# A change to a kernel

A Trainium2 kernel in raw Bass. Each change is traced through the code before it is run; then its result is given, and at the end why.

## The inputs

The reference program's inputs, by name, type and shape:

~~~text
x: float32 [6250, 128]
src: int32 [106250]
dst: int32 [106250]
edge_type_4: int32 [106250]
edge_weight: float32 [106250]
L0_gnn_W: float32 [128, 128]
L0_gnn_b: float32 [128]
L1_gnn_W1: float32 [4, 256, 128]
L1_gnn_b1: float32 [4, 128]
L1_gnn_W2: float32 [4, 128, 128]
L1_gnn_b2: float32 [4, 128]
L1_gnn_W_ih: float32 [384, 128]
L1_gnn_W_hh: float32 [384, 128]
L1_gnn_b_ih: float32 [384]
L1_gnn_b_hh: float32 [384]
~~~

## The kernel

This version passes the check below. Parts that the changes do not touch are left out, as marked.

~~~python
from contextlib import ExitStack
import numpy as np
import concourse.bass as bass
from concourse import mybir
from concourse.alu_op_type import AluOpType as ALU
F32 = mybir.dt.float32
BF16 = mybir.dt.bfloat16
I32 = mybir.dt.int32
U8 = mybir.dt.uint8
ACT = mybir.ActivationFunctionType
AX = mybir.AxisListType.X
P = 128
WIN = 32
GT = 4
PR = 2
GP = GT // PR
NG = 4
UT = GT * NG
CW = 125
# ... lines 20 to 23 left out
def gnn_program(nc, x, src, dst, etype, eweight, W0, b0, W1, b1, W2, b2, Wih, Whh, bih, bhh, out):
    N, D = x.shape
    E = src.shape[0]
    T = W1.shape[0]
    KEYS = WIN * T
    NCH = N // CW
    NTILE = -(-E // P)
    NB = -(-NTILE // UT)
    NT = NB * UT
    NBLK = 4
    PB = NT // PR // NBLK
    NCOL = NT + UT
    NW = -(-N // WIN)
    NPAD = NW * WIN
# ... lines 38 to 55 left out
    with ExitStack() as ctx:
        def sb(name, shape, dt=F32):
            return ctx.enter_context(nc.sbuf_tensor(name, shape, dt))
        def sem(name):
            return ctx.enter_context(nc.semaphore(name))
        xs = sb("xs", [P, NCH + 1, D + T + 1])
        accs = sb("accs", [P, NPAD * T])
# ... lines 63 to 77 left out
        src4_t = sb("src4_t", [P, NCOL], I32)
# ... lines 79 to 93 left out
        ident = sb("ident", [P, P])
# ... lines 95 to 99 left out
        w2 = sb("w2", [P, T, D])
        b2s = sb("b2s", [T, D])
        wih = sb("wih", [P, 3, D])
        whh = sb("whh", [P, 3, D])
        b1r = sb("b1r", [P, T * D])
        bg = sb("bg", [P, 6])
        brz = sb("brz", [P, 2])
        G = sb("G", [P, NG, GT, D])
        rowno = sb("rowno", [P, 2, UT], I32)
        hot = sb("hot", [P, NG, GT, KEYS])
# ... lines 110 to 112 left out
        rows = sb("rows", [P, 2, GT, D])
# ... lines 114 to 124 left out
        h1b = sb("h1b", [P, 3, CW])
# ... lines 126 to 144 left out
        cntb = sb("cntb", [T + 1, 2, CW])
        g_cnt = cntb[:, 0, :]
        NGRP = NT // GT
        R0, R1 = 6, 10
        FW = D + T + 1
        HR = 4
        TO = NBLK * PR
        NPAIR = NCH // 2
        NOCT = NT // (NBLK * PR)
# ... lines 154 to 172 left out
        class ByRow:
            def __init__(self, name, tiles, rows_of, numbers, ahead=None):
                self.tiles, self.rows_of, self.numbers = tiles, rows_of, numbers
                self.sem = ahead.sem if ahead else [sem(f"s_rows_{name}_{q}") for q in range(2)]
                self.known = ahead.known if ahead else sem(f"s_numbers_{name}")
# ... lines 178 to 184 left out
            def here(self, j):
                return self.sent[j % 2] + 16 * sum(self.size(i) for i in range(j % 2, j + 1, 2))
        def spread(n, first, steps, per_step, unit, t, taken=()):
# ... lines 188 to 206 left out
        rows_act1 = ByRow("act", spread(15, 2, 196, 1, GT, GT - 1, [k // GT for k, _ in rows_sp1.tiles]),
                          lambda j: w1a[:, 2 + j % 2, :], w1b[0:1, 2:4, :].rearrange("p a d -> p (a d)").bitcast(I32), rows_act0)
        alone0, alone1 = ({k: (rows, j) for rows in who for j, (k, _) in enumerate(rows.tiles)}
                          for who in ((rows_sp0, rows_act0), (rows_sp1, rows_act1)))
        assert NTILE == NT - 1 and NTILE % GT == 3 and len({k // GT for k in alone1}) == len(alone1) == 26 and len(alone0) == 27
        def gathered0(o, h):
            return 16 * sum(o_ * TO + t not in alone0 and o_ * TO + t < NTILE
                            for o_ in range(o % R0, o + 1, R0) for t in range(h * GT, (h + 1) * GT))
        def gathered1(g):
            return 16 * sum(g_ * GT + t not in alone1 and g_ * GT + t < NTILE for g_ in range(g % R1, g + 1, R1) for t in range(GT))
# ... lines 217 to 233 left out
        def slot1(k):
            if k < NG:
                return G[:, k]
            if k < 2 * NG:
                return edge0[:, (k - NG) * GT * D:(k - NG + 1) * GT * D].rearrange("p (t d) -> p t d", d=D)
            return g_more[:, k - 2 * NG]
        stf = st[:, :, :].rearrange("p a b -> p (a b)")
        gru = stf[:, 0:5 * CW].rearrange("p (a b) -> p a b", a=5)
        o_st = stf[:, 2 * T * D:2 * T * D + D]
        pb = [ctx.enter_context(nc.psum_tensor(f"bank{i}", [P, 512], F32)) for i in range(8)]
        s = {n: sem("s_" + n) for n in (
# ... lines 245 to 254 left out
        s_x = [sem(f"s_x{i}") for i in range(NPC)]
        s_g0 = [[sem(f"s_gather0_{q}_{h}") for h in range(2)] for q in range(R0)]
        s_t = [sem(f"s_t{i}") for i in range(len(T_PIECES))]
        s_g1 = [sem(f"s_gather1_{q}") for q in range(R1)]
        s_xl = [sem(f"s_xrows{q}") for q in range(2)]
        s_k = [sem(f"s_keys{q}") for q in range(2)]
        s_ld = [sem(f"s_ld{q}") for q in range(3)]
        s_q = [sem(f"s_qwin{q}") for q in range(NG)]
        class Steps:
            def __init__(self, key, names, ahead=1):
                self.sem, self.names, self.m, self.ahead = s[key], names.split(), len(names.split()), ahead
            def start(self, eng):
                eng.sem_inc(self.sem, self.ahead * self.m)
            def at(self, name, c, back=0):
                return c * self.m + ((self.ahead - back) * self.m + self.names.index(name) + 1)
            def wait(self, eng, name, c, back=0):
                eng.wait_ge(self.sem, self.at(name, c, back))
            def done(self, ins):
                ins.then_inc(self.sem, 1)
# ... lines 274 to 300 left out
        SUM_BANK = (0, 2, 3, 6)
# ... lines 302 to 317 left out
        def sp_bases(eng):
            eng.wait_ge(s["prep"], 5)
            with nc.allow_non_contiguous_dma(reason="one column of 104 numbers"):
                eng.dma_start(base_tab[0:NT // PR].rearrange("(p g) -> p g", p=PB), base_i[:, 0:NBLK]).then_inc(s["baseout"], 16)
                eng.dma_start(base_tab[NT // PR:].rearrange("(p a) -> p a", a=1), base_i[:, NBLK:]).then_inc(s["baseout"], 16)
        def sp_weights(eng):
# ... lines 324 to 326 left out
            eng.dma_start(b2s[:, :], b2).then_inc(s["w12_in"], 16)
# ... lines 328 to 353 left out
        def rows0_part(eng, rows, j, a, b):
# ... lines 355 to 359 left out
            for r in range(a, b):
                if r % BATCH == 0:
                    rows.held[:] = row_values(eng, rows, j, r, (N - 1) * ROW)
                eng.dma_start(row_bytes(rows, j, r), h0_bytes[bass.ds(rows.held[r % BATCH], ROW)].rearrange("(a d) -> a d", a=1)).then_inc(rows.sem[j % 2], 16)
        def rows1(eng, rows, step):
            for j, a, b in rows.at.get(step, ()):
                rows1_part(eng, rows, j, a, b)
        def rows1_part(eng, rows, j, a, b):
            if a == 0:
                eng.wait_ge(rows.known, 16 * (rows.loads + j + 1))
                row_numbers(eng, rows, j + 1, place_tab1)
                if j >= 2:
                    eng.wait_ge(s["sum1"], rows.tiles[j - 2][0] // GT + 1)
            for r in range(a, b):
                if r % BATCH == 0:
                    rows.held[:] = row_values(eng, rows, j, r, (N * T - 1) * ROW)
                eng.dma_start(row_bytes(rows, j, r), p_bytes[bass.ds(rows.held[r % BATCH], ROW)].rearrange("(a d) -> a d", a=1)).then_inc(rows.sem[j % 2], 16)
        def sp_x(eng):
            for h in range(2):
                eng.wait_ge(s_g0[0][h], 16 * GT)
# ... lines 380 to 383 left out
            for a, b in PIECES:
                for h in HALVES:
                    eng.dma_start(xs[h, a:b, 0:D], x_mod[h, a:b, :]).then_inc(s["x_again"], 16)
# ... lines 387 to 398 left out
        def act_w0(eng):
            eng.wait_ge(s["w0_in"], 17)
            eng.activation(w0t[:, :], pb[2][:, 0:D], ACT.Copy).then_inc(s["w0_set"], 1)
        def act_weights(eng):
# ... lines 403 to 405 left out
            eng.activation(bg[:, :], pb[3][:, 384:390], ACT.Copy).then_inc(s["sets"], 1)
        def act_turned(eng, ks):
            for k in ks:
# ... lines 409 to 412 left out
                eng.activation(hot_rows[:, k % 4, 0:n * CW], pb[k % 2][:, 0:n * CW], ACT.Relu).then_inc(s["tab_c"], 1)
        def act_float(eng, k, a, a_i):
            eng.wait_ge(s[k], EDGES_IN)
            eng.activation(a, a_i, ACT.Copy).then_inc(s["floats"], 1)
# ... lines 417 to 432 left out
        def act_row_numbers(eng):
            eng.activation(src_i, src_a, ACT.Copy, scale=float(ROW)).then_inc(s["row_no"], 1)
            eng.wait_ge(s["keys_in"], 1)
            eng.activation(typ_i, src4_a, ACT.Copy, scale=float(ROW)).then_inc(s["row_no"], 1)
        def act_wrap(eng, to, copied):
            eng.wait_ge(s["preC"], copied)
            eng.activation(to[:, NT:], to[:, 0:UT], ACT.Copy).then_inc(s["wrap"], 1)
        def pe_prologue(eng):
# ... lines 441 to 446 left out
            eng.transpose(pb[2][:, 0:D], w_raw[:, 0, :], ident[:, :]).then_inc(s["w0_in"], 1)
# ... lines 448 to 473 left out
        def pe_weights(eng):
# ... lines 475 to 479 left out
            eng.transpose(pb[3][:, 384:390], bg_raw, ident[0:6, 0:6]).then_inc(s["wT"], 1)
# ... lines 481 to 507 left out
        def pool_sums(eng):
            eng.memset(xs[:, :, :], 0.0).then_inc(s["xs_pad"], 1)
        in_order = [0]
        def seq(eng, ins):
            in_order[0] += 1
            ins.then_inc(s["step"], 1)
            eng.wait_ge(s["step"], in_order[0])
# ... lines 515 to 542 left out
        def dve_octets(eng):
            seq(eng, eng.tensor_scalar(oct_f[:, 2:3], oct_f[:, 1:2], float(CW), None, ALU.mult))
            seq(eng, eng.tensor_tensor(oct_f[:, 3:4], oct_f[:, 0:1], oct_f[:, 2:3], ALU.subtract))
            eng.tensor_scalar(oct_d[:, :], ident[0:PB, 0:PB], oct_f[:, 3:4], None, ALU.mult).then_inc(s["oct"], 1)
        def dve_flag(eng):
# ... lines 548 to 551 left out
            eng.tensor_scalar(base_f[:, :], base_f[:, :], badp[0:PB, 1:2], None, ALU.mult).then_inc(s["prep"], 1)
# ... lines 553 to 556 left out
            eng.tensor_scalar(oct_f[:, 3:4], badp[0:PB, 1:2], float(CW), None, ALU.mult).then_inc(s["rel_go"], 1)
# ... lines 558 to 561 left out
        def dve_rel(eng):
# ... lines 563 to 566 left out
            eng.tensor_tensor(rel_o, rel_o, key_o, ALU.subtract).then_inc(s["rel_in"], 1)
        def dve_keys(eng):
            eng.wait_ge(s["rel_in"], 1)
            eng.wait_ge(s["floats"], 2)
            eng.scalar_tensor_tensor(src4_a, src_a, float(T), typ_a, ALU.mult, ALU.add).then_inc(s["keys_in"], 1)
            seq(eng, eng.tensor_tensor(cap_a, dst_i, bcast(base_f[:, :], PR * P), ALU.subtract))
            eng.scalar_tensor_tensor(key_a, cap_a, float(T), typ_a, ALU.mult, ALU.add).then_inc(s["keys_in"], 1)
            eng.scalar_tensor_tensor(key16.rearrange("p (g e) -> p g e", g=NBLK), cap_a, float(T), typ_a,
                                     ALU.mult, ALU.add).then_inc(s["key16_in"], 1)
# ... lines 576 to 619 left out
        def dve_scales(eng, b, here):
# ... lines 621 to 627 left out
            eng.scalar_tensor_tensor(sh, sh, -1.0, r, ALU.mult, ALU.mult).then_inc(s["stats0"], 1)
            eng.tensor_scalar(q, r, 2.0, None, ALU.mult).then_inc(s["stats0"], 1)
# ... lines 630 to 690 left out
        def layer(eng, step, chunk, sweep_start=None, sweep_end=None):
# ... lines 692 to 717 left out
        def pairs_in(eng, key, g, back=0, p=0):
            eng.wait_ge(s[key], g.pair + (RING * GP - back * GP + p))
        def bases(eng, pair, many, top=LASTB):
# ... lines 721 to 726 left out
        def next_rownos(eng, layer_no, table, ev, g):
            eng.tensor_copy(rowno[:, layer_no, g.slot * GT:(g.slot + 1) * GT],
                            table[:, bass.ds(g.col + UT, GT)]).then_inc(s[ev], 1)
        def sums_in(eng, key, pairs):
            eng.wait_ge(s[key], pairs + RING * GP)
        def l0_pool(eng):
# ... lines 733 to 740 left out
            eng.memset(accs[:, 0:A0], 0.0).then_inc(s["zero"], 1)
            def step(j, n, q, w, left):
# ... lines 743 to 745 left out
                for t in range(GT):
                    k = g.slot * GT + t
                    eng.indirect_dma_start(G[:, g.slot, t, :], None, h0_tab,
                                           bass.IndirectOffsetOnAxis(rowno[:, 0, k:k + 1], 0)).then_inc(s_g0[g.slot + 1][0], 16)
            layer(eng, step, lambda c, pairs, k: None, sweep_end=sweep_end)
        def l0_dve(eng):
            eng.sem_inc(s["hot0"], RING)
            eng.sem_inc(s["acc0"], RING * GP)
# ... lines 754 to 758 left out
            def hots(g):
                cols = bass.ds(g.col, GT)
                eng.wait_ge(*grp("out0", g, NG))
                eng.tensor_tensor(typew[:, g.slot, :, 0:T], mid(iota[:, 0:T], GT), bcast(typ_t[:, cols], T), ALU.is_equal)
                eng.tensor_copy(typew[:, g.slot, :, T:T + 1], w_t[:, cols].unsqueeze(2))
                eng.tensor_tensor(nodehot[:, g.slot], mid(iota[:, 0:WIN], GT), bcast(rel_t[:, cols], WIN),
                                  ALU.is_equal).then_inc(s["dv0"], 1)
                eng.wait_ge(s["dv0"], g.gi + 1)
                eng.tensor_tensor(nodew[:, g.slot], nodehot[:, g.slot], bcast(w_t[:, cols], WIN),
                                  ALU.mult).then_inc(s["hot0"], 1)
# ... lines 769 to 790 left out
            def chunk(c, pairs, k):
                xc = xs[0:CW, bass.ds(c, 1), 0:D].rearrange("p a d -> p (a d)")
                if k == 0:
                    MP.wait(eng, "agg", c)
# ... lines 795 to 805 left out
        def l0_act(eng):
# ... lines 807 to 809 left out
            eng.activation(accs[:, A0:], nought[:, :].to_broadcast([P, NPAD * T - A0]), ACT.Copy).then_inc(s["zeroed"], 1)
            MA.start(eng)
            def chunk(c, pairs, k):
                cols = bass.ds(c * CW, CW)
                if k == 0:
                    sums_in(eng, "acc0", pairs)
                    eng.wait_ge(s["st_c"], c * 16 + 16)
                    MP.wait(eng, "agg", c, 1)
# ... lines 818 to 835 left out
        def l0_pe(eng):
# ... lines 837 to 841 left out
            def step(j, n, q, w, left):
                g = Group(j, n, q)
                eng.wait_ge(*grp("hot0", g))
                eng.wait_ge(s_g0[g.slot + 1][0], g.gathered)
# ... lines 846 to 894 left out
        def l1_pool(eng):
            def sweep_end(w):
                eng.wait_ge(s["out1"], (w + 1) * (NB * NG) + RING)
# ... lines 898 to 905 left out
            def step(j, n, q, w, left):
                g = Group(j, n, q)
                eng.wait_ge(s["idx1"], g.gi + 1)
                eng.wait_ge(*grp("sum1", g, NG))
                apart(eng)
                for t in range(GT):
                    k = g.slot * GT + t
                    eng.indirect_dma_start(G[:, g.slot, t, :], None, p_rows,
                                           bass.IndirectOffsetOnAxis(rowno[:, 1, k:k + 1], 0)).then_inc(s_g1[g.slot], 16)
            layer(eng, step, lambda c, pairs, k: None, sweep_end=sweep_end)
        def l1_sp(eng):
            for k in ("st_p", "st_q", "st_h", "st_c"):
                eng.wait_ge(s[k], ALL_STORED)
            def chunk(c, pairs, k):
                if k == 0:
                    UD.wait(eng, "diff", c, 1)
                    eng.dma_start(h1s[:, :], h_tab[bass.ds(c * P, P), :]).then_inc(s["upd_ld"], 16)
                    eng.dma_start(g_cnt[0:T, :], c_tab[bass.ds(c * T, T), :]).then_inc(s["upd_ld"], 16)
                if k == NG - 1:
                    UD.wait(eng, "out", c)
                    eng.dma_start(out[bass.ds(c * CW, CW), :], o_st[0:CW, :]).then_inc(s["upd_st"], 16)
            AHEAD = NG // 2
            def windows(g, w):
                eng.wait_ge(*grp("exp1", g, NG))
                for p in range(GP):
                    b = w * WIN
                    eng.dma_start(qwin[:, g.slot, p, :], q_rows[bass.ds(b * T, KEYS), :]).then_inc(s_q[g.slot], 16)
# ... lines 933 to 939 left out
            eng.wait_ge(s["upd_st"], 16 * NCH + 16)
        def l1_dve(eng):
            eng.sem_inc(s["hot1"], RING)
            eng.sem_inc(s["sum1"], RING)
            eng.sem_inc(s["acc1"], RING * GP)
# ... lines 945 to 949 left out
            MA.wait(eng, "zero", NCH - 1)
            def hots(g):
                eng.wait_ge(*grp("out1", g, NG))
                eng.tensor_tensor(hot[:, g.slot], mid(iota[:, :], GT), bcast(key_t[:, bass.ds(g.col, GT)], KEYS),
                                  ALU.is_equal).then_inc(s["hot1"], 1)
            def total(g):
                eng.wait_ge(*grp("exp1", g))
                eng.wait_ge(s_g1[g.slot], g.gathered)
                eng.wait_ge(*grp("out1", g, 2))
                eng.tensor_tensor(rows[:, g.two], pb[2 + g.two][:, :].rearrange("p (t d) -> p t d", d=D), G[:, g.slot],
                                  ALU.add).then_inc(s["sum1"], 1)
                next_rownos(eng, 1, src4_t, "idx1", g)
            def step(j, n, q, w, left):
# ... lines 963 to 967 left out
                eng.wait_ge(*grp("out1", g))
                for p in range(GP):
                    pairs_in(eng, "acc1", g, p=p)
                    a = accs[:, bass.ds(w * WIN * T, KEYS)]
                    eng.tensor_tensor(a, pb[4 + g.two][:, p * KEYS:(p + 1) * KEYS], a, ALU.add).then_inc(s["acc1"], 1)
# ... lines 973 to 976 left out
            def sweep_end(w):
                eng.wait_ge(s["hot1"], (w + 1) * (NB * NG) + RING)
                eng.tensor_scalar(key_t[:, :], key_t[:, :], float(-KEYS), None, ALU.add).then_inc(s["shift"], 1)
                eng.wait_ge(s["shift"], w + (1 + NW))
                eng.wait_ge(s["swept1"], w + 1)
            def chunk(c, pairs, k):
                d, n_, z, r, h = gru[:, 4, :], gru[:, 3, :], gru[:, 2, :], gru[:, 1, :], h1s[:, :]
# ... lines 984 to 1000 left out
        def l1_act(eng):
            eng.sem_inc(s["tc1"], RING)
            eng.sem_inc(s["relu1"], RING)
            UA.start(eng)
            eng.activation(tiny[:, 1:2], tiny[:, 0:1], ACT.Sigmoid)
            def hot_copy(g):
                eng.wait_ge(*grp("tr1", g))
                eng.wait_ge(*grp("exp1", g, 2))
                eng.activation(hotT[:, g.two, :], pb[g.two][:, :], ACT.Copy).then_inc(s["tc1"], 1)
            def relu(g):
                eng.wait_ge(*grp("sum1", g))
                eng.activation(rows[:, g.two], rows[:, g.two], ACT.Relu).then_inc(s["relu1"], 1)
# ... lines 1013 to 1022 left out
            def chunk(c, pairs, k):
                if k == 0:
                    UP.wait(eng, "agg", c)
                    UP.wait(eng, "gates", c, 1)
                    UA.done(eng.activation(gru[:, 0, :], pb[6][:, 0:CW], ACT.Copy))
                if k == 1:
                    UP.wait(eng, "gates", c)
                    UD.wait(eng, "zdiff", c, 1)
                    UA.done(eng.activation(gru[:, 1, :], pb[6][:, 128:128 + CW], ACT.Sigmoid, bias=brz[:, 0:1]))
                    UA.done(eng.activation(gru[:, 2, :], pb[6][:, 256:256 + CW], ACT.Sigmoid, bias=brz[:, 1:2]))
                if k == 2:
                    UD.wait(eng, "pre", c)
                    UD.wait(eng, "new", c, 1)
                    UA.done(eng.activation(gru[:, 3, :], gru[:, 4, :], ACT.Tanh, bias=bg[:, 2:3]))
            layer(eng, step, chunk, sweep_start)
        def l1_pe(eng):
            for k in ("tr1", "exp1", "out1"):
                eng.sem_inc(s[k], RING)
            UP.start(eng)
            R = NW * NT // PR
            sums_in(eng, "acc0", R)
            MD.wait(eng, "q", NCH - 1)
            MA.wait(eng, "p", NCH - 1)
            def turn(g):
                eng.wait_ge(*grp("hot1", g))
                eng.wait_ge(*grp("tc1", g, 2))
                for t in range(GT):
                    ins = eng.transpose(pb[g.two][:, t * P:(t + 1) * P], hot[:, g.slot, t, :], ident[:, :])
                ins.then_inc(s["tr1"], 1)
            def expand(g):
                eng.wait_ge(*grp("tc1", g))
                eng.wait_ge(s_q[g.slot], g.loaded)
                eng.wait_ge(*grp("sum1", g, 2))
                for t in range(GT):
                    ins = eng.matmul(pb[2 + g.two][:, t * D:(t + 1) * D], hotT[:, g.two, t * P:(t + 1) * P],
                                     qwin[:, g.slot, t // PR, :], start=True, stop=True)
                ins.then_inc(s["exp1"], 1)
            def sums(g):
                eng.wait_ge(*grp("relu1", g))
                pairs_in(eng, "acc1", g, back=1)
                for t in range(GT):
                    p = t // PR
                    ins = eng.matmul(pb[4 + g.two][:, p * KEYS:(p + 1) * KEYS], rows[:, g.two, t, :], hot[:, g.slot, t, :],
                                     start=t % PR == 0, stop=t % PR == PR - 1)
                ins.then_inc(s["out1"], 1)
# ... lines 1068 to 1078 left out
            def chunk(c, pairs, k):
                agg, h = gru[:, 0, :], h1s[:, :]
                if k == 0:
                    sums_in(eng, "acc1", pairs)
                    eng.wait_ge(s["upd_ld"], c * 32 + 32)
                    UA.wait(eng, "agg", c, 1)
                    keys = accs[:, bass.ds(c * (CW * T), CW * T)].rearrange("p (n t) -> p t n", t=T)
                    for t in range(T):
                        eng.matmul(pb[6][:, 0:CW], w2[:, t, :], keys[:, t, :], start=(t == 0), stop=False)
                    UP.done(eng.matmul(pb[6][:, 0:CW], b2s[:, :], g_cnt[0:T, :], start=False, stop=True))
                if k == 1:
                    UA.wait(eng, "agg", c)
                    UA.wait(eng, "z", c, 1)
                    UD.wait(eng, "pre", c, 1)
                    for g in range(2):
                        o = pb[6][:, 128 * (g + 1):128 * (g + 1) + CW]
                        eng.matmul(o, wih[:, g, :], agg, start=True, stop=False)
                        eng.matmul(o, whh[:, g, :], h, start=False, stop=True)
                    eng.matmul(pb[7][:, 0:CW], wih[:, 2, :], agg, start=True, stop=True)
                    UP.done(eng.matmul(pb[7][:, 128:128 + CW], whh[:, 2, :], h, start=True, stop=True))
                if k == 2:
                    UD.wait(eng, "new", c)
                    UD.wait(eng, "out", c, 1)
                    UP.done(eng.transpose(pb[7][0:CW, 256:256 + D], gru[:, 4, :], ident[:, :]))
            layer(eng, step, chunk, sweep_start)
        def ready(c):
            return NG * (c + LAG)
        def chunk_at(g, after):
            c, r = divmod(g - after, NG)
# ... lines 1108 to 1115 stand in the diff
        STEP_OF = [tuple(4 * u + 2 * (LAG + 1) + i for i in range(3)) for u in range(NPAIR - 1)] + [
            (NOCT - 2, NOCT - 1, NOCT - 1), (NOCT, NOCT + 1, NOCT + 2)]
        def units_at(o):
            return [(u, i) for u, steps in enumerate(STEP_OF) for i, step in enumerate(steps) if step == o]
        def summed(u):
            return 2 * (UNITS[u][-1] + LAG)
        def octet_rows(eng, o, table):
            for t in range(TO):
                k = o * TO + t
                if k in alone0 or k >= NTILE:
                    continue
                eng.indirect_dma_start(slot0(o % R0)[:, t, 0:D], None, table,
                                       bass.IndirectOffsetOnAxis(src_t[:, k:k + 1], 0)).then_inc(s_g0[o % R0][t // GT], 16)
        def pool_first_octet(eng):
            eng.wait_ge(s["preC"], 1)
            octet_rows(eng, 0, x)
        def f0_pool(eng):
            for o in range(1, NOCT):
                if o >= R0:
                    eng.wait_ge(s["out0"], o - R0 + 1)
# ... lines 1136 to 1138 left out
        def f0_dve(eng):
# ... lines 1140 to 1145 left out
            def hots(o):
                cols, G0 = slice(o * TO, (o + 1) * TO), slot0(o % R0)
                if o >= HR:
                    eng.wait_ge(s["out0"], o - HR + 1)
                eng.tensor_copy(G0[:, :, D + T:FW], w_t[:, cols].unsqueeze(2))
                eng.tensor_tensor(G0[:, :, D:D + T], mid(iota_p[:, 0:T], TO), bcast(typ_t[:, cols], T), ALU.is_equal)
                eng.tensor_tensor(ones_of(o % HR), mid(iota_p[:, 0:CW], TO), bcast(rel_t[:, cols], CW),
                                  ALU.is_equal).then_inc(s["hot0"], 1)
            def edge_stats(o):
                b = o % 2
                sh, va, r = e_shift[b], e_var[b], e_r[b]
                for h in range(2):
                    eng.wait_ge(s_g0[o % R0][h], gathered0(o, h))
                if o >= 2:
                    eng.wait_ge(s["dv0"], 2 * o - 2)
                for t in range(TO):
                    ins = eng.bn_stats(est[b][:, t, :], slot0(o % R0)[:, t, 0:D])
                seq(eng, ins)
# ... lines 1164 to 1166 left out
                seq(eng, eng.tensor_tensor(r, mean_e, mean_o, ALU.subtract))
                seq(eng, eng.scalar_tensor_tensor(r, r, 0.25, r, ALU.mult, ALU.mult))
                eng.scalar_tensor_tensor(va, va, 1.0 / D, r, ALU.mult, ALU.add).then_inc(s["e_var"], 1)
            def edge_scales(o):
# ... lines 1171 to 1173 left out
                seq(eng, eng.tensor_tensor(r, q, q, ALU.mult))
                seq(eng, eng.tensor_tensor(r, r, va, ALU.add))
                seq(eng, eng.reciprocal(r, r))
                seq(eng, eng.tensor_tensor(r, r, q, ALU.mult))
                seq(eng, eng.scalar_tensor_tensor(sc, r, 2.0, w_t[:, o * TO:(o + 1) * TO], ALU.mult, ALU.mult))
                eng.scalar_tensor_tensor(sh, sh, -0.5, sc, ALU.mult, ALU.mult).then_inc(s["e_scale"], 1)
            def bias_rows(p):
                eng.wait_ge(s["acc0"], summed(p))
                eng.wait_ge(s_xl[p % 2], 16 * (p // 2 + 1))
                for k, c in enumerate(UNITS[p]):
                    row = x_in[p % 2][:, k, :]
                    ins = eng.scalar_tensor_tensor(row, b0bc[0:CW, :], xs[0:CW, c, FW - 1:FW], row, ALU.mult, ALU.add)
                seq(eng, ins)
            def x1_rows(p):
                eng.wait_ge(s["c_w0"], p + 1)
                cs, n = UNITS[p], len(UNITS[p])
                eng.tensor_tensor(xs[0:CW, cs[0]:cs[0] + n, 0:D], pb[4][0:CW, 0:n * D].rearrange("p (c d) -> p c d", c=n),
# ... lines 1191 to 1221 left out
            def gather_sums(o, b):
# ... lines 1223 to 1225 left out
                got = pb[SUM_BANK[o % 4]][0:CW, 0:FW]
# ... lines 1227 to 1230 left out
            for o in range(-SEEN0, STEPS0):
# ... lines 1232 to 1242 left out
                if 1 <= o <= NOCT:
                    if o == 1:
                        eng.wait_ge(s["basein"], 16)
                    if (o - 1) % 4 == 0:
                        first = bases(eng, NT // PR + o - 1, 4, NCH - 1)
# ... lines 1248 to 1256 left out
        def f0_act(eng):
            eng.wait_ge(s["preT"], 6)
            ZW = -(-(NPAD * T - Z0) // NUNIT)
            def zero(ap):
                eng.activation(ap, nought[0:ap.shape[0], :].to_broadcast([ap.shape[0], ap.shape[1]]), ACT.Copy).then_inc(s["zeroed"], 1)
# ... lines 1262 to 1271 left out
            def weigh(o):
                G0 = slot0(o % R0)
                for h in range(2):
                    rows0(eng, rows_act0, 2 * (o - WEIGHED0) + h)
                    eng.wait_ge(s_g0[o % R0][h], gathered0(o, h))
                    for t in range(h * GT, (h + 1) * GT):
# ... lines 1278 to 1280 left out
                        if k in alone0:
                            rows, j = alone0[k]
                            eng.wait_ge(rows.sem[j % 2], rows.here(j))
# ... lines 1284 to 1295 left out
            def sums_out(p):
# ... lines 1297 to 1300 left out
                eng.activation(sT[:, 0:n], pb[4][:, 0:n], ACT.Copy).then_inc(s["c_sT"], 1)
            def counts(p):
# ... lines 1303 to 1305 left out
                eng.activation(cnt_pair[:, 0:n], pb[4][0:T, 256:256 + n], ACT.Copy).then_inc(s["c_cnt"], 1)
# ... lines 1307 to 1309 left out
            def hidden(p):
# ... lines 1311 to 1315 left out
                eng.activation(h1_pair[:, 0:n], pb[4][:, 0:n], ACT.Relu, scale=2.0).then_inc(s["c_h1"], 1)
            def p_out(p):
# ... lines 1318 to 1323 left out
                for c in UNITS[p]:
                    eng.activation(p_st(c % 2), pb[PQ_BANK[c % 2]][0:CW, :], ACT.Copy).then_inc(s["c_pe"], 1)
# ... lines 1326 to 1353 left out
            eng.wait_ge(s["out0"], NOCT)
            zero(accs[:, 0:F0])
            zero(accs[:, F0:Z0])
        def f0_pe(eng):
# ... lines 1358 to 1360 left out
            def octet(o):
# ... lines 1362 to 1364 left out
                last = min(TO, NTILE - o * TO) - 1
# ... lines 1366 to 1383 left out
            def turned(p):
                eng.wait_ge(s["c_nrm"], p + 1)
                for k in range(len(UNITS[p])):
                    ins = eng.transpose(pb[4][:, k * CW:(k + 1) * CW], st[0:CW, 0, k * D:(k + 1) * D], ident[0:CW, 0:CW])
                ins.then_inc(s["c_hT"], 1)
            def counts_turned(p):
                eng.wait_ge(s["c_h1"], p + 1)
                for k, c in enumerate(UNITS[p]):
                    ins = eng.transpose(pb[4][0:T, 256 + k * CW:256 + (k + 1) * CW], xs[0:CW, c, D:D + T], ident[0:CW, 0:CW])
                ins.then_inc(s["c_ct"], 1)
            def rows_of(p, weights, before, done):
                if p == 0:
                    eng.wait_ge(s["w12_in"], W12_IN)
                eng.wait_ge(s["c_h1"], p + 1)
                if before is not None:
                    eng.wait_ge(s[before[0]], before[1])
                for k, c in enumerate(UNITS[p]):
                    ins = eng.matmul(pb[PQ_BANK[c % 2]][0:CW, :], h1_pair[:, k * CW:(k + 1) * CW],
                                     weights[:, :, :].rearrange("f t g -> f (t g)"), start=True, stop=True)
                ins.then_inc(s[done], 1)
            for o in range(STEPS0):
                for p, i in units_at(o):
# ... lines 1406 to 1408 left out
                    if i == 1:
                        turned(p)
                        rows_of(p, w1a, ("c_qe", p) if p else None, "c_p")
                    if i == 2:
                        rows_of(p, w1b, ("c_pe", UNITS[p][-1] + 1), "c_q")
                        counts_turned(p)
                if o < NOCT:
                    octet(o)
        def f0_sp(eng):
# ... lines 1418 to 1428 left out
            def p_rows_out(p):
# ... lines 1430 to 1437 left out
                eng.dma_start(h_rows[:, cs[0]:cs[0] + n, :], h1b[:, 0:n, :]).then_inc(s["st_h"], 16)
            def q_rows_out(p):
# ... lines 1440 to 1445 left out
                eng.dma_start(c_rows[:, cs[0]:cs[0] + n, :], cntb[0:T, 0:n, :]).then_inc(s["st_c"], 16)
            eng.wait_ge(s["row_st"], 32)
            row_numbers(eng, rows_sp0, 0, place_tab0)
            eng.wait_ge(s["tab"], 32 * len(T_PIECES))
            for o in range(STEPS0 + 1):
                for p, i in units_at(o):
                    if i == 1:
                        p_rows_out(p)
                    if i == 2:
                        q_rows_out(p)
                rows0(eng, rows_sp0, o)
        PQ_STORED = 16 + 32 * NCH
        def f1_pool(eng):
            eng.wait_ge(s["out0"], NOCT)
            eng.wait_ge(s["preC"], 5)
            eng.wait_ge(s["st_p"], PQ_STORED)
            for g in range(NGRP):
                if g >= R1:
                    eng.wait_ge(s["sum1"], g - R1 + 1)
                for t in range(GT):
# ... lines 1466 to 1473 stand in the diff
            for k in ("st_h", "st_c"):
                eng.wait_ge(s[k], 16 + 16 * NUNIT)
            def windows(g, base):
                if g >= NG:
                    eng.wait_ge(s["exp1"], g - NG + 1)
                for p in range(GP):
                    b = base[g % NG * GP + p]
                    eng.dma_start(qwin[:, g % NG, p, :], q_rows[bass.ds(b * T, KEYS), :]).then_inc(s_q[g % NG], 16)
            def keys_of(o):
                if o >= 2:
                    eng.wait_ge(s["hot1"], 2 * o - 2)
                row = key_tab[o * TO * P:(o + 1) * TO * P].rearrange("(a e) -> a e", a=1)
                eng.dma_start(key_rows[o % 2], row.to_broadcast([P, TO * P])).then_inc(s_k[o % 2], 16)
            eng.wait_ge(s["key_st"], 16)
            eng.wait_ge(s["acc0"], NOCT)
            keys_of(0)
            keys_of(1)
            def node_rows(c):
                if c >= 3:
                    eng.wait_ge(s["u_new"], c - 2)
                if c >= 2:
                    eng.wait_ge(s["u_agg"], c - 1)
                eng.dma_start(h1b[:, c % 3, :], h_tab[c * P:(c + 1) * P, :]).then_inc(s_ld[c % 3], 16)
                eng.dma_start(cntb[0:T, c % 2, :], c_tab[c * T:(c + 1) * T, :]).then_inc(s_ld[c % 3], 16)
            def finished(c):
                eng.wait_ge(s["u_add"], c + 1)
                eng.dma_start(out[c * CW:(c + 1) * CW, :], o_st[0:CW, :]).then_inc(s["upd_st"], 16)
            eng.wait_ge(s["row_st"], 32)
            row_numbers(eng, rows_sp1, 0, place_tab1)
            for g in range(-2, STEPS1):
                if g + 2 < NGRP:
                    if (g + 2) % NG == 0:
                        base = bases(eng, (g + 2) * GP, NG * GP)
                    windows(g + 2, base)
                if g >= 0 and g % 2 == 1 and (g + 1) // 2 + 1 < NOCT:
                    keys_of((g + 1) // 2 + 1)
                if (c := chunk_at(g, -2)) is not None:
                    node_rows(c)
                if (c := chunk_at(g, U_ST)) is not None:
                    finished(c)
                rows1(eng, rows_sp1, g)
            eng.wait_ge(s["upd_st"], 16 * NCH + 16)
        def f1_dve(eng):
            dve_gate_bias(eng)
            for k in ("st_p", "st_q"):
                eng.wait_ge(s[k], PQ_STORED)
            def hots(g):
                if g >= NG:
                    eng.wait_ge(s["out1"], g - NG + 1)
                eng.tensor_tensor(hot[:, g % NG], mid(iota_p, GT), bcast(key_t[:, g * GT:(g + 1) * GT], KEYS), ALU.is_equal)
                o, half = divmod(g, 2)
                eng.wait_ge(s_k[o % 2], 16 * (o // 2 + 1))
                if g >= HT:
# ... lines 1527 to 1533 stand in the diff
                    eng.wait_ge(s["out1"], g - 1)
                got = pb[2 + g % 2][:, :].rearrange("p (t d) -> p t d", d=D)
                n = next((t for t in range(GT) if g * GT + t in alone1), GT)
                ins = eng.tensor_tensor(rows[:, g % 2, 0:n], got[:, 0:n], slot1(g % R1)[:, 0:n], ALU.add)
                if n < GT:
                    r_, j = alone1[g * GT + n]
                    eng.wait_ge(r_.sem[j % 2], r_.here(j))
                    ins = eng.tensor_tensor(rows[:, g % 2, n], got[:, n], r_.rows_of(j), ALU.add)
# ... lines 1542 to 1579 stand in the diff
                    add_x(c)
                if (c := chunk_at(g, U_PRE)) is not None:
# ... lines 1582 to 1603 stand in the diff
                    eng.wait_ge(s["u_new"], c)
                eng.activation(gru[:, 3, :], gru[:, 4, :], ACT.Tanh, bias=bg[:, 2:3]).then_inc(s["u_tanh"], 1)
            eng.wait_ge(s["c_q"], NUNIT)
            eng.wait_ge(s["row_st"], 32)
# ... lines 1608 to 1622 stand in the diff
                eng.wait_ge(s[k], n)
            def expand(g):
                eng.wait_ge(s["hot1"], g + 1)
                eng.wait_ge(s_q[g % NG], 16 * GP * (g // NG + 1))
                if g >= 2:
                    eng.wait_ge(s["sum1"], g - 1)
                for t in range(min(GT, NTILE - g * GT)):
                    ins = eng.matmul(pb[2 + g % 2][:, t * D:(t + 1) * D], hotT[:, g % HT, t * P:(t + 1) * P],
                                     qwin[:, g % NG, t // PR, :], start=True, stop=True)
                ins.then_inc(s["exp1"], 1)
            def sums(g):
# ... lines 1634 to 1680 stand in the diff
            eng.wait_ge(s["prep"], 1)
            ordered = nc.values_load(flag_i[0:1, 0:1], engines=[eng.engine], min_val=0, max_val=1)
            before = in_order[0]
            with eng.If(ordered):
                for f in fast:
                    f(eng)
            in_order[0] = before
            with eng.Else():
                for f in general:
                    f(eng)
        block = ctx.enter_context(nc.Block())
        @block.sync
        def _(eng):
            sp_prologue(eng)
            choose(eng, [sp_table_rows, sp_bases, sp_weights, sp_base_row, sp_keys, sp_row_numbers, f0_sp, f1_sp],
                   [sp_weights, sp_keys, sp_x, sp_store_h0, l0_sp, l1_sp])
        @block.scalar
        def _(eng):
# ... lines 1699 to 1707 left out
            act_wrap(eng, src4_t, 5)
# ... lines 1709 to 1749 left out
~~~

## The check

Each version is built for the chip and then run in the instruction-level simulator with its race detector on. The run must end, and the outputs must be finite and agree with the reference within bounds. A version can fail by a data race, a semaphore race, a deadlock, NaN or inf, wrong values, a read of memory that it has not written, or a refusal by the build. The simulator fills memory that was never written with NaN and refuses most reads of bytes that still belong to an earlier tile.

## Change 1, to the kernel above

~~~diff
--- before.py
+++ after.py
@@ -1108,8 +1108,13 @@
             c -= LAG
             return c if r == 0 and 0 <= c < NCH else None
         STEPS0 = NOCT + 3
-        STEPS1 = NGRP + 12
-        U_AGG, U_AGGC, U_GATE, U_RZ, U_PRE, U_TANH, U_NEW, U_OUT, U_ADD, U_ST = 1, 1, 3, 3, 5, 5, 7, 8, 9, 11
+        STEPS1 = NGRP + 8
+        U_HID, U_AGG, U_AGGC, U_GATE, U_RZ, U_PRE, U_TANH, U_NEW, U_OUT, U_ADD, U_ST = -1, 0, 0, 1, 1, 2, 2, 4, 4, 5, 7
+        LASTG, LAST_SEM = NGRP - 1, s_g0[0][0]
+        LAST_SEEN = gathered0((NOCT - 1) // R0 * R0, 0) + 16
+        LAST_T = GT - 3
+        def chunk_bank(c):
+            return pb[2 if c == NCH - 1 else 7]
         SEEN0, WEIGHED0 = 3, 1
         UNITS = [range(2 * p, 2 * p + 2) for p in range(NPAIR - 1)] + [range(NCH - 2, NCH - 1), range(NCH - 1, NCH)]
         NUNIT = len(UNITS)
@@ -1466,8 +1471,9 @@
                     k = g * GT + t
                     if k in alone1 or k >= NTILE:
                         continue
+                    signal = LAST_SEM if g == LASTG and t == LAST_T else s_g1[g % R1]
                     eng.indirect_dma_start(slot1(g % R1)[:, t, :], None, p_rows,
-                                           bass.IndirectOffsetOnAxis(src4_t[:, k:k + 1], 0)).then_inc(s_g1[g % R1], 16)
+                                           bass.IndirectOffsetOnAxis(src4_t[:, k:k + 1], 0)).then_inc(signal, 16)
         def f1_sp(eng):
             for k in ("st_p", "st_q"):
                 eng.wait_ge(s[k], PQ_STORED)
@@ -1527,7 +1533,21 @@
                     eng.wait_ge(s["exp1"], g - HT + 1)
                 eng.tensor_scalar(hotT[:, g % HT, :], key_rows[o % 2][:, half * GT * P:(half + 1) * GT * P], part[:, :], None,
                                   ALU.is_equal).then_inc(s["hot1"], 1)
+            def total_last():
+                g = LASTG
+                r_, j = alone1[NTILE - 1]
+                got = pb[2 + g % 2][:, :].rearrange("p (t d) -> p t d", d=D)
+                eng.wait_ge(s["exp1"], g + 1)
+                eng.wait_ge(s["out1"], g - 1)
+                eng.wait_ge(r_.sem[j % 2], r_.here(j))
+                eng.tensor_tensor(rows[:, g % 2, LAST_T + 1], got[:, LAST_T + 1], r_.rows_of(j), ALU.add)
+                eng.wait_ge(s_g1[g % R1], gathered1(g) - 16)
+                eng.tensor_tensor(rows[:, g % 2, 0:LAST_T], got[:, 0:LAST_T], slot1(g % R1)[:, 0:LAST_T], ALU.add).then_inc(s["sum1"], 1)
+                eng.wait_ge(LAST_SEM, LAST_SEEN)
+                eng.tensor_tensor(rows[:, g % 2, LAST_T], got[:, LAST_T], slot1(g % R1)[:, LAST_T], ALU.add).then_inc(s["sum1"], 1)
             def total(g):
+                if g == LASTG:
+                    return total_last()
                 eng.wait_ge(s["exp1"], g + 1)
                 eng.wait_ge(s_g1[g % R1], gathered1(g))
                 if g >= 2:
@@ -1542,38 +1562,39 @@
                 ins.then_inc(s["sum1"], 1)
             d, n_, z, r = gru[:, 4, :], gru[:, 3, :], gru[:, 2, :], gru[:, 1, :]
             def candidate(c):
-                eng.wait_ge(s["u_rz"], c + 1)
+                eng.wait_ge(s["u_rz"], 2 * c + 1)
                 if c:
                     eng.wait_ge(s["u_out"], c)
-                seq(eng, eng.scalar_tensor_tensor(d, pb[7][:, 128:128 + CW], bg[:, 5:6], r, ALU.add, ALU.mult))
-                eng.tensor_tensor(d, pb[7][:, 0:CW], d, ALU.add).then_inc(s["u_pre"], 1)
+                eng.wait_ge(s["u_gate"], 3 * c + 2)
+                seq(eng, eng.scalar_tensor_tensor(d, chunk_bank(c)[:, 128:128 + CW], bg[:, 5:6], r, ALU.add, ALU.mult))
+                eng.tensor_tensor(d, chunk_bank(c)[:, 0:CW], d, ALU.add).then_inc(s["u_pre"], 1)
+                eng.wait_ge(s["u_rz"], 2 * c + 2)
+                eng.tensor_tensor(r, h1b[:, c % 3, :], z, ALU.mult)
+                seq(eng, eng.tensor_scalar(z, z, -1.0, 1.0, ALU.mult, ALU.add))
             def blend(c):
                 eng.wait_ge(s["u_tanh"], c + 1)
-                seq(eng, eng.tensor_tensor(d, h1b[:, c % 3, :], n_, ALU.subtract))
-                seq(eng, eng.tensor_tensor(d, d, z, ALU.mult))
-                eng.tensor_tensor(d, d, n_, ALU.add).then_inc(s["u_new"], 1)
+                seq(eng, eng.tensor_tensor(d, n_, z, ALU.mult))
+                eng.tensor_tensor(d, d, r, ALU.add).then_inc(s["u_new"], 1)
             def add_x(c):
                 eng.wait_ge(s["u_out"], c + 1)
                 eng.wait_ge(s["upd_st"], c * 16 + 16)
-                eng.tensor_tensor(o_st[0:CW, :], pb[0][0:CW, 0:D], xs[0:CW, c, 0:D], ALU.add).then_inc(s["u_add"], 1)
+                eng.tensor_tensor(o_st[0:CW, :], pb[7][0:CW, 384:384 + D], xs[0:CW, c, 0:D], ALU.add).then_inc(s["u_add"], 1)
             def add_up(g):
                 if g == 0:
                     eng.wait_ge(s["zeroed"], 2)
                     eng.wait_ge(s["c_pe"], NCH)
                 if g % NG == 0:
                     base[:] = bases(eng, g * GP, NG * GP)
-                eng.wait_ge(s["out1"], g + 1)
-                for p in range(GP):
-                    if g or p:
-                        eng.wait_ge(s["acc1"], g * GP + p)
+                for i in range(GP):
+                    p = GP - 1 - i if g == LASTG else i
+                    if g == LASTG or i == 0:
+                        eng.wait_ge(s["out1"], g + 1 + i)
+                    if g or i:
+                        eng.wait_ge(s["acc1"], g * GP + i)
                     a = accs[:, bass.ds(base[g % NG * GP + p] * T, KEYS)]
                     eng.tensor_tensor(a, pb[4 + g % 2][:, p * KEYS:(p + 1) * KEYS], a, ALU.add).then_inc(s["acc1"], 1)
             base = []
             for g in range(-3, STEPS1):
-                if 0 <= g + 1 < NGRP:
-                    total(g + 1)
-                if g + 3 < NGRP:
-                    hots(g + 3)
                 if 0 <= g - 1 < NGRP:
                     add_up(g - 1)
                 if (c := chunk_at(g, U_ADD)) is not None:
@@ -1582,22 +1603,33 @@
                     candidate(c)
                 if (c := chunk_at(g, U_NEW)) is not None:
                     blend(c)
+                if 0 <= g + 1 < NGRP:
+                    total(g + 1)
+                if g + 3 < NGRP:
+                    hots(g + 3)
         def f1_act(eng):
             eng.activation(tiny[:, 1:2], tiny[:, 0:1], ACT.Sigmoid)
             def relu(g):
                 eng.wait_ge(s["sum1"], g + 1)
-                eng.activation(rows[:, g % 2], rows[:, g % 2], ACT.Relu).then_inc(s["relu1"], 1)
+                if g < LASTG:
+                    eng.activation(rows[:, g % 2], rows[:, g % 2], ACT.Relu).then_inc(s["relu1"], 1)
+                    return
+                first = rows[:, g % 2, 0:LAST_T + 2:LAST_T + 1]
+                eng.activation(first, first, ACT.Relu).then_inc(s["relu1"], 1)
+                eng.wait_ge(s["sum1"], g + 2)
+                eng.activation(rows[:, g % 2, LAST_T], rows[:, g % 2, LAST_T], ACT.Relu).then_inc(s["relu1"], 1)
             def agg_copy(c):
                 eng.wait_ge(s["u_agg"], c + 1)
                 if c:
-                    eng.wait_ge(s["u_gate"], c)
-                eng.activation(gru[:, 0, :], pb[6][:, 0:CW], ACT.Copy).then_inc(s["u_aggc"], 1)
+                    eng.wait_ge(s["u_gate"], 3 * c)
+                eng.activation(gru[:, 0, :], chunk_bank(c)[:, 256:256 + CW], ACT.Copy).then_inc(s["u_aggc"], 1)
             def gates(c):
-                eng.wait_ge(s["u_gate"], c + 1)
+                eng.wait_ge(s["u_gate"], 3 * c + 1)
                 if c:
                     eng.wait_ge(s["u_new"], c)
-                eng.activation(gru[:, 1, :], pb[6][:, 128:128 + CW], ACT.Sigmoid, bias=brz[:, 0:1])
-                eng.activation(gru[:, 2, :], pb[6][:, 256:256 + CW], ACT.Sigmoid, bias=brz[:, 1:2]).then_inc(s["u_rz"], 1)
+                eng.activation(gru[:, 1, :], pb[0][:, 0:CW], ACT.Sigmoid, bias=brz[:, 0:1]).then_inc(s["u_rz"], 1)
+                eng.wait_ge(s["u_gate"], 3 * c + 3)
+                eng.activation(gru[:, 2, :], pb[6][:, 0:CW], ACT.Sigmoid, bias=brz[:, 1:2]).then_inc(s["u_rz"], 1)
             def tanh(c):
                 eng.wait_ge(s["u_pre"], c + 1)
                 if c:
@@ -1608,15 +1640,15 @@
             eng.wait_ge(s["st_p"], PQ_STORED)
             row_numbers(eng, rows_act1, 0, place_tab1)
             for g in range(-1, STEPS1):
+                if (c := chunk_at(g, U_TANH)) is not None:
+                    tanh(c)
                 if g + 1 < NGRP:
                     relu(g + 1)
-                rows1(eng, rows_act1, g)
-                if (c := chunk_at(g, U_TANH)) is not None:
-                    tanh(c)
                 if (c := chunk_at(g, U_AGGC)) is not None:
                     agg_copy(c)
                 if (c := chunk_at(g, U_RZ)) is not None:
                     gates(c)
+                rows1(eng, rows_act1, g)
         def f1_pe(eng):
             eng.wait_ge(s["acc0"], NOCT)
             for k, n in (("c_h1", NUNIT), ("c_pe", NCH), ("c_qe", NUNIT)):
@@ -1634,47 +1666,63 @@
                 eng.wait_ge(s["relu1"], g + 1)
                 if g >= 2:
                     eng.wait_ge(s["acc1"], (g - 1) * GP)
-                last = min(GT, NTILE - g * GT) - 1
-                for t in range(last + 1):
-                    p = t // PR
-                    ins = eng.matmul(pb[4 + g % 2][:, p * KEYS:(p + 1) * KEYS], rows[:, g % 2, t, :], hot[:, g % NG, t, :],
-                                     start=t % PR == 0, stop=t % PR == PR - 1 or t == last)
-                ins.then_inc(s["out1"], 1)
+                sum_p = [pb[4 + g % 2][:, p * KEYS:(p + 1) * KEYS] for p in range(GP)]
+                if g < LASTG:
+                    for t in range(GT):
+                        ins = eng.matmul(sum_p[t // PR], rows[:, g % 2, t, :], hot[:, g % NG, t, :],
+                                         start=t % PR == 0, stop=t % PR == PR - 1)
+                    ins.then_inc(s["out1"], 1)
+                    return
+                eng.matmul(sum_p[1], rows[:, g % 2, LAST_T + 1, :], hot[:, g % NG, LAST_T + 1, :],
+                           start=True, stop=True).then_inc(s["out1"], 1)
+                eng.matmul(sum_p[0], rows[:, g % 2, 0, :], hot[:, g % NG, 0, :], start=True, stop=False)
+                eng.wait_ge(s["relu1"], g + 2)
+                eng.matmul(sum_p[0], rows[:, g % 2, LAST_T, :], hot[:, g % NG, LAST_T, :],
+                           start=False, stop=True).then_inc(s["out1"], 1)
             agg, d = gru[:, 0, :], gru[:, 4, :]
             def agg_of(c):
                 eng.wait_ge(s["acc1"], ready(c) * GP)
+                keys = accs[:, c * CW * T:(c + 1) * CW * T].rearrange("p (n t) -> p t n", t=T)
+                for t in range(T):
+                    eng.matmul(chunk_bank(c)[:, 256:256 + CW], w2[:, t, :], keys[:, t, :], start=(t == 0), stop=False)
+                eng.matmul(chunk_bank(c)[:, 256:256 + CW], b2s[:, :], cntb[0:T, c % 2, :], start=False, stop=True).then_inc(s["u_agg"], 1)
+            r_sum, z_sum = pb[0][:, 0:CW], pb[6][:, 0:CW]
+            def hidden_part(c):
+                h = h1b[:, c % 3, :]
                 eng.wait_ge(s_ld[c % 3], 32 * (c // 3 + 1))
                 if c:
-                    eng.wait_ge(s["u_rz"], c)
-                keys = accs[:, c * CW * T:(c + 1) * CW * T].rearrange("p (n t) -> p t n", t=T)
-                for t in range(T):
-                    eng.matmul(pb[6][:, 0:CW], w2[:, t, :], keys[:, t, :], start=(t == 0), stop=False)
-                eng.matmul(pb[6][:, 0:CW], b2s[:, :], cntb[0:T, c % 2, :], start=False, stop=True).then_inc(s["u_agg"], 1)
+                    eng.wait_ge(s["u_rz"], 2 * c)
+                    eng.wait_ge(s["u_pre"], c)
+                if c == NCH - 1:
+                    eng.wait_ge(s["sum1"], LASTG)
+                eng.matmul(r_sum, whh[:, 0, :], h, start=True, stop=False)
+                eng.matmul(z_sum, whh[:, 1, :], h, start=True, stop=False)
+                eng.matmul(chunk_bank(c)[:, 128:128 + CW], whh[:, 2, :], h, start=True, stop=True)
             def gates_of(c):
-                h = h1b[:, c % 3, :]
                 eng.wait_ge(s["u_aggc"], c + 1)
-                if c:
-                    eng.wait_ge(s["u_pre"], c)
-                for k in range(2):
-                    o = pb[6][:, 128 * (k + 1):128 * (k + 1) + CW]
-                    eng.matmul(o, wih[:, k, :], agg, start=True, stop=False)
-                    eng.matmul(o, whh[:, k, :], h, start=False, stop=True)
-                eng.matmul(pb[7][:, 0:CW], wih[:, 2, :], agg, start=True, stop=True)
-                eng.matmul(pb[7][:, 128:128 + CW], whh[:, 2, :], h, start=True, stop=True).then_inc(s["u_gate"], 1)
+                eng.matmul(r_sum, wih[:, 0, :], agg, start=False, stop=True).then_inc(s["u_gate"], 1)
+                if 0 < c < NCH - 1:
+                    eng.wait_ge(s["u_add"], c)
+                eng.matmul(chunk_bank(c)[:, 0:CW], wih[:, 2, :], agg, start=True, stop=True).then_inc(s["u_gate"], 1)
+                eng.matmul(z_sum, wih[:, 1, :], agg, start=False, stop=True).then_inc(s["u_gate"], 1)
             def turned(c):
                 eng.wait_ge(s["u_new"], c + 1)
                 if c:
                     eng.wait_ge(s["u_add"], c)
-                eng.transpose(pb[0][0:CW, 0:D], d, ident[:, :]).then_inc(s["u_out"], 1)
+                if c + 1 < NCH - 1:
+                    eng.wait_ge(s["u_aggc"], c + 2)
+                eng.transpose(pb[7][0:CW, 384:384 + D], d, ident[:, :]).then_inc(s["u_out"], 1)
             for g in range(-2, STEPS1):
                 if g + 2 < NGRP:
                     expand(g + 2)
+                if (c := chunk_at(g, U_HID)) is not None:
+                    hidden_part(c)
                 if 0 <= g < NGRP:
                     sums(g)
+                if (c := chunk_at(g, U_AGG)) is not None:
+                    agg_of(c)
                 if (c := chunk_at(g, U_OUT)) is not None:
                     turned(c)
-                if (c := chunk_at(g, U_AGG)) is not None:
-                    agg_of(c)
                 if (c := chunk_at(g, U_GATE)) is not None:
                     gates_of(c)
         def choose(eng, fast, general):
~~~

### Trace

1. The hunks, in order.
 - Constants: `STEPS1` becomes `NGRP + 8`, the `U_*` offsets shrink, and `U_HID`, `LASTG`, `LAST_SEM = s_g0[0][0]`, `LAST_SEEN`, `LAST_T` and `chunk_bank` (bank 7, or bank 2 for the last chunk) are added.
 - `f1_pool`: one gather of the last group signals `LAST_SEM`.
 - DVE: `total_last`, `candidate` and `blend` are rewritten, `add_x` reads `pb[7][.., 384:]`, `add_up` treats the last group pair by pair, and the step order changes.
 - ACT: `relu` is split for the last group, `agg_copy` and `gates` use other banks and counts, and the step order changes.
 - PE: `sums` is split for the last group, `agg_of`, `hidden_part`, `gates_of` and `turned` are rearranged over banks 0, 2, 6 and 7, and the step order changes.

2. Numbers. The allowance "one column of 104 numbers" fits NT/PR = 104, so NT = 208, NGRP = 52, NOCT = 26, NTILE = 207. Then LASTG = 51 with tiles 204, 205 and 206, and LAST_T = 1. `summed` for the last unit must reach NOCT, so NCH-1+LAG = 13 and the last chunk has `ready` = 52. Its `U_ST` step is 59, inside `STEPS1` = 60. The step range holds.

3. Does `LAST_SEM` mix with old increments? `s_g0[0][0]` takes octets 0, 6, 12, 18 and 24, half 0. `LAST_SEEN = gathered0((NOCT - 1) // R0 * R0, 0) + 16` counts exactly o = 24 plus one gather. Pool issues it only after `eng.wait_ge(s["out0"], NOCT)`, when those waits are over. The other printed users (`sp_x`, `octet_rows`) are the general branch or earlier. `s_g1[1]` then lacks one 16, which matches `gathered1(g) - 16`. No semaphore race. `alone1[NTILE - 1]` needs tile 206 in that table; lines that fill the table are left out, so that key is not decided here.

4. `total_last` and `relu`. `out1 >= 50` means `sums(49)` has read `rows[:, 1]`. DVE writes tile 2, then tile 0 (`sum1` = 52), then tile 1 (`sum1` = 53). ACT's slice `0:3:2` is tiles 0 and 2, and tile 1 waits for 53. Does ACT's strided slice clash with DVE's write of tile 1? The bytes are disjoint. The passing `hots(o)` likewise writes strided columns of `slot0` beside gathers into columns 0:D, with no wait between them in the printed lines, so interleaved disjoint float32 columns in SBUF are tolerated. Tile 2 rides on the next DVE increment; the Trainium skill's TensorE and PSUM pages describe the VectorE queue as strict FIFO.

5. Deadlock in the new step order? Take chunk c with base B = 4(c+LAG).
 - PE at B runs `sums(B)`, `agg_of(c)`, `turned(c-1)`. `agg_of` needs `add_up(B-1)`, first in DVE step B, which needs `sums(B-1)`.
 - `turned(c-1)` needs `blend(c-1)` (DVE step B, fed by tanh at ACT step B-2) and `u_aggc` c+1 (ACT step B, fed by `agg_of(c)`, already issued).
 - `gates_of(c)` at B+1 needs `u_add` c from DVE step B+1, which needs `turned(c-1)` and `sums(B)`.
 - `gates(c)` at ACT B+1 follows `relu(B+2)`, needing `total(B+2)` from DVE B+1, needing `expand(B+2)` from PE step B.
 - `candidate(c)` at DVE B+2 needs only B+1 work.
 - `hidden_part(13-LAG)` at step 51 waits for `sum1 >= 51`, `total(50)` at DVE step 49.
 Every edge points to an earlier place, so there is no cycle in the printed code.

6. Banks of the chunk work.
 - Bank 7: columns 0:125, 128:253, 256:381 and 384:512 are disjoint, yet the code waits. `turned` has `eng.wait_ge(s["u_aggc"], c + 2)`, and `gates_of` has `eng.wait_ge(s["u_add"], c)` before the 0:CW write. Both can only be there for the shared bank.
 - `hidden_part(c)` waits for `u_pre` c. `candidate(c-1)` follows `add_x(c-2)` on DVE, so its reads of bank 7 are over.
 - `r_sum` in bank 0 and `z_sum` in bank 6 each hold one open group, and `u_rz >= 2c` guards the next start.
 - The last chunk's bank 2 was last read by `total(50)`, covered by `sum1 >= 51`. `total_last` reads bank 3.
 These close.

7. `candidate` and `blend`: r becomes h·z and z becomes 1-z after `u_rz` 2c+2. `blend` computes n·(1-z) + h·z, which equals the old (h-n)z+n. `gates(c+1)` overwrites r and z after `u_new`, and `node_rows(c+3)` overwrites h1b after `u_new`. Values are right.

8. Last group in `sums` against `add_up`. g = 51 uses bank `4 + 51 % 2` = 5 on both sides. PE issues:
 `eng.matmul(sum_p[1], ... start=True, stop=True).then_inc(s["out1"], 1)` (`out1` = 52), then at once
 `eng.matmul(sum_p[0], rows[:, g % 2, 0, :], ... start=True, stop=False)`, and after `relu1 >= 53` the tile 1 matmul, also into `sum_p[0]` (`out1` = 53).
 DVE for i = 0 takes p = 1, waits `out1 >= g + 1 + i` = 52, and reads `pb[5][:, KEYS:2*KEYS]`. Is PE held off bank 5 during that read? Its only wait on DVE's adds is `eng.wait_ge(s["acc1"], (g - 1) * GP)` = 100, which covers group 49. Nothing waits for `acc1` = 103 between the two halves. The columns differ, but bank and partitions are the same.

9. Does that matter? The Trainium skill's PSUM page says a TensorE write and a VectorE read of one bank and quadrant collide even at disjoint columns, are not arbitrated, and must be guarded by bank. Here both use all 128 partitions of bank 5, and the read's `out1` wait is met just as PE goes on to the tile 0 matmul. The tile 1 matmul is likewise unordered with the read. The second DVE read, at `out1 >= 53`, follows all PE writes and is safe. The old code had one `out1` increment after all matmuls of the group, so no such window existed. `sum_p[0]`'s `start=True` only clears written bits of the finished `sum_p[1]`; its data stay, so the values themselves are not the issue.

10. Weighing. The semaphore reuse, step order and chunk banks close. The open fault is bank 5 in the last group: DVE's early add of pair 1 is unordered with PE's two matmuls for pair 0, on every run through the fast branch. The unseen key `alone1[NTILE - 1]` is a lesser doubt. The forecast is a data race in the form of a PSUM bank conflict.

Verdict before the run: it fails with a data race (chance of passing: 17 in 100).

### Result

The version failed with a data race.

~~~text
PsumBankConflict: PSUM bank conflict (core 0): DVE READ(bank5) and the earlier PE WRITE(bank5) both use PSUM bank 5, partitions 0-31, and nothing orders them: the earlier instruction is PE instruction #3441 and engine DVE is only synchronized with PE instructions through #3439.
Prior Instruction I-33764 :  PE Matmult wait:S[s_relu1]>=209 out=[dt.float32@bank5_set:[[512, 128], [1, 128]]] in=[dt.float32@hot_set+1664:[[2048, 128], [1, 128]], dt.float32@rows_set+640:[[1024, 128], [1, 128]]] start_tensor_calc=False stop_tensor_calc=True tile_size=(128, 128) tile_position=(0, 0)  update:S[s_out1]++1
Current Instruction I-45436 : DVE TensorTensor out=[dt.float32@accs_set:R[DVE_tmp_45441][[25088, 128], [1, 128]]] in=[dt.float32@bank5_set+128:[[512, 128], [1, 128]], dt.float32@accs_set:R[DVE_tmp_45441][[25088, 128], [1, 128]]] op=AluOpType.add  update:S[s_acc1]++1
~~~

## Trying a fix

Step 8 of the trace found it. PE #3441, waiting `s_relu1` and raising `s_out1`, is the tile 1 matmul into `sum_p[0]`; DVE I-45436 is `add_up`'s read of pair 1 at `bank5_set+128`, ordered only through #3439, the `sum_p[1]` matmul.

~~~diff
--- before.py
+++ after.py
@@ -1116,4 +1116,6 @@
         def chunk_bank(c):
             return pb[2 if c == NCH - 1 else 7]
+        def sum_bank(g, p):
+            return pb[4 + (g + 1 if g == LASTG and p == 0 else g) % 2]
         SEEN0, WEIGHED0 = 3, 1
         UNITS = [range(2 * p, 2 * p + 2) for p in range(NPAIR - 1)] + [range(NCH - 2, NCH - 1), range(NCH - 1, NCH)]
@@ -1593,5 +1595,5 @@
                         eng.wait_ge(s["acc1"], g * GP + i)
                     a = accs[:, bass.ds(base[g % NG * GP + p] * T, KEYS)]
-                    eng.tensor_tensor(a, pb[4 + g % 2][:, p * KEYS:(p + 1) * KEYS], a, ALU.add).then_inc(s["acc1"], 1)
+                    eng.tensor_tensor(a, sum_bank(g, p)[:, p * KEYS:(p + 1) * KEYS], a, ALU.add).then_inc(s["acc1"], 1)
             base = []
             for g in range(-3, STEPS1):
@@ -1667,5 +1669,5 @@
                 if g >= 2:
                     eng.wait_ge(s["acc1"], (g - 1) * GP)
-                sum_p = [pb[4 + g % 2][:, p * KEYS:(p + 1) * KEYS] for p in range(GP)]
+                sum_p = [sum_bank(g, p)[:, p * KEYS:(p + 1) * KEYS] for p in range(GP)]
                 if g < LASTG:
                     for t in range(GT):
@@ -1676,4 +1678,5 @@
                 eng.matmul(sum_p[1], rows[:, g % 2, LAST_T + 1, :], hot[:, g % NG, LAST_T + 1, :],
                            start=True, stop=True).then_inc(s["out1"], 1)
+                eng.wait_ge(s["acc1"], g * GP)
                 eng.matmul(sum_p[0], rows[:, g % 2, 0, :], hot[:, g % NG, 0, :], start=True, stop=False)
                 eng.wait_ge(s["relu1"], g + 2)
~~~

Pair 0 of `LASTG` moves to bank 4, so DVE can read pair 1 in bank 5 meanwhile. The wait for `acc1` at `g * GP` puts PE's first write after the previous group's last read of bank 4. That add needs only `sums` of the previous group, already issued, so no cycle appears. The add's own waits still order both reads. The remaining risk is a hidden conflict in the last chunk's banks or the strided `relu`. Chance of passing: 85 in 100.

The patched version passed the check.

The run confirms that the patched version builds and passes in simulation; it was not run on a chip. It cures the fault: pair 0 has a bank that DVE has finished with. It gives up overlap between tile 0's matmul and the previous group's adds. Holding that matmul in bank 5 for `acc1` at `g * GP + 1` is another place. "needs only `sums` of the previous group" is false: DVE reaches that add after `total_last`.

## Why change 1 failed

The Trainium skill's PSUM page gives the rule: two engines may not use one bank and quadrant at once, disjoint columns included. It reports error 1004 and wrong data, so a chip is exposed too; not run there. Before the change, `out1` rose once, after all matmuls of a group, so DVE never read a bank that the same group was still filling.

The trace in hindsight. Steps 8 and 9 decided it, with the right pair of accesses and the right cause. Step 2 is false: "NT = 208, NGRP = 52". The 104 rows are PB = NT/PR/NBLK, so NT = 832, NGRP = 208, NOCT = 104, NTILE = 831, LASTG = 207.

Numbers carried on are false too. Step 2: `STEPS1` "= 60" is 216, the tiles "204, 205 and 206" are 828 to 830, "NCH-1+LAG = 13" is 52, `ready` "= 52" is 208 and the `U_ST` step "59" is 215. Step 3: "o = 24" is 102, so the octets run 0, 6, ..., 102, and `gathered0` counts all of them; `s_g1[1]` is `s_g1[7]` and "tile 206" is 830. Step 4: `out1 >= 50` is 206, `sums(49)` is `sums(205)`, `sum1` "= 52" is 208 and "= 53" is 209, as is the 53 that tile 1 waits for. Step 5: `hidden_part(13-LAG)` at step 51 is `hidden_part(52-LAG)` at step 207, `sum1 >= 51` is 207, and `total(50)` at DVE step 49 is `total(206)` at step 205. Step 6: `total(50)` is `total(206)` and `sum1 >= 51` is 207. Step 8: "g = 51" is 207, `acc1` "= 103" is 415, "= 100" is 412 and covers group 205, `out1` "= 52" is 208, "= 53" and `relu1 >= 53` are 209. Step 9: `out1 >= 53` is 209.

The parity of the last group survives, so bank 5 stands. The failing version was built and run, so the unseen key `alone1[NTILE - 1]` exists. The patched version's pass settles the step order and the semaphore reuse in simulation.

To carry over. When a PSUM group's single completion increment is split so that a reader starts early, check that the producer's remaining matmuls go to another bank, or to other quadrants of that bank, or wait for that read; disjoint columns of the bank do not separate them.
